# A change to a kernel

A Trainium2 kernel in Tile for eight cores. Each change is traced through the code before it is run; then its result is given, and at the end why.

## The inputs

From the reference program:

~~~python
kernel_name = 'mk_early_fusion_d1_tok_img768_r4_e32d27'
~~~

The reference program's inputs, by name, type and shape, before any split over the cores:

~~~text
x: bfloat16 [16, 3, 96, 96]
txt: bfloat16 [16, 32, 192]
L0_tok_W: bfloat16 [192, 768]
L0_tok_bias: bfloat16 [192]
L0_attn_qkv_w: bfloat16 [576, 192]
L0_attn_qkv_b: bfloat16 [576]
L0_attn_proj_w: bfloat16 [192, 192]
L0_attn_proj_b: bfloat16 [192]
L0_ffn_Wg: bfloat16 [192, 4]
L0_ffn_bg: bfloat16 [4]
L0_ffn_We: bfloat16 [4, 192, 8]
L0_ffn_be: bfloat16 [4, 8]
L0_ffn_W1: bfloat16 [4, 8, 192, 768]
L0_ffn_b1: bfloat16 [4, 8, 768]
L0_ffn_W2: bfloat16 [4, 8, 768, 192]
L0_ffn_b2: bfloat16 [4, 8, 192]
~~~

## The kernel

This version passes the check below.

~~~python
import concourse.bass as bass
from concourse import mybir
from concourse.masks import make_identity
from concourse.kernels.custom_comms.mesh import tile_mesh_allgather_device, tile_mesh_alltoall_device
BF = mybir.dt.bfloat16
F32 = mybir.dt.float32
ACT = mybir.ActivationFunctionType
ALU = mybir.AluOpType
AX = mybir.AxisListType
ALL = ("core_a", "core_b", "hbm")
GRP = [list(range(8))]
N = 68
def input_shard_spec():
    return {
        "x": (ALL, None, None, None),
        "txt": (ALL, None, None),
        "L0_ffn_We": (("core_a", "core_b"), None, None),
        "L0_ffn_be": (("core_a", "core_b"), None),
        "L0_ffn_W1": (("core_a", "core_b"), "hbm", None, None),
        "L0_ffn_b1": (("core_a", "core_b"), "hbm", None),
        "L0_ffn_W2": (("core_a", "core_b"), "hbm", None, None),
        "L0_ffn_b2": (("core_a", "core_b"), "hbm", None),
    }
def kernel(tc, ins, outs):
    nc = tc.nc
    ins = {k: v[tuple(slice(None) for _ in v.shape)] for k, v in ins.items()}
    out = outs[0][:, :, :]
    with tc.tile_pool(name="c", bufs=1) as cp, tc.tile_pool(name="w", bufs=2) as wp, \
            tc.tile_pool(name="ps", bufs=1, space=bass.MemoryType.PSUM) as pp:
        _body(nc, tc, ins, out, cp, wp, pp)
def _body(nc, tc, ins, out, cp, wp, pp):
    def sm(shape, dt):
        return pp.tile(shape, dt, name="sm", tag="sm", bufs=4)
    ident = cp.tile([128, 128], BF, name="ident")
    make_identity(nc, ident[:])
    x_sb = cp.tile([96, 2, 6, 96], BF, name="x_sb")
    xv = x_sb[:].rearrange("(q s) b ph w -> s q b ph w", s=2)
    tokw = cp.tile([96, 2, 768], BF, name="tokw")
    txt = cp.tile([96, 2, 192], BF, name="txt")
    qw_in = cp.tile([96, 6, 192], BF, name="qw_in")
    wqkv = cp.tile([97, 2, 36, 32], BF, name="wqkv")
    pw_in = cp.tile([96, 2, 192], BF, name="pw_in")
    pwp = cp.tile([96, 2, 12, 32], BF, name="pwp")
    nc.vector.memset(txt[:], 0.0)
    nc.vector.memset(pwp[:], 0.0)
    nc.vector.memset(wqkv[:], 0.0)
    nc.vector.memset(wqkv[96:97, 1, 24, 16:17], 1.0)
    nc.sync.dma_start(out=tokw[:], in_=ins["L0_tok_W"].rearrange("(t p) k -> p t k", p=96))
    for b in range(2):
        for s in range(2):
            for c in range(3):
                eng = nc.scalar if s else nc.sync
                eng.dma_start(out=x_sb[32 * c + s:32 * c + 32:2, b, :, 0:96 - 8 * s],
                              in_=ins["x"][b, c].rearrange("(ph pi) w -> pi ph w", pi=16)[:, :, 8 * s:96])
        if b == 0:
            nc.gpsimd.dma_start(out=txt[0:32], in_=ins["txt"].rearrange("b n c -> n b c"))
            nc.gpsimd.dma_start(out=txt[32:33, 0, :], in_=ins["L0_tok_bias"].unsqueeze(0))
            nc.gpsimd.dma_start(out=qw_in[:], in_=ins["L0_attn_qkv_w"].rearrange("(t p) c -> p t c", p=96))
            nc.gpsimd.dma_start(out=pw_in[:], in_=ins["L0_attn_proj_w"].rearrange("(t p) c -> p t c", p=96))
    with nc.allow_non_contiguous_dma(reason="small biases"):
        nc.gpsimd.dma_start(out=pwp[:, :, 0, 16:17], in_=ins["L0_attn_proj_b"].rearrange("(t p o) -> p t o", p=96, o=1))
        nc.gpsimd.dma_start(out=wqkv[96:97, 1, :, 0:16], in_=ins["L0_attn_qkv_b"].rearrange("(o h d) -> o h d", o=1, d=16))
    nc.scalar.preload_act_table_set("natural_log_exp_and_others")
    sel = cp.tile([96, 2, N], BF, name="sel")
    nc.vector.memset(sel[:], 0.0)
    nc.gpsimd.affine_select(out=sel[0:32, 0], in_=sel[0:32, 0], compare_op=ALU.not_equal, fill=1.0, base=36,
                            pattern=[[-1, N]], channel_multiplier=1)
    nc.vector.memset(sel[32:33, 1, 0:36], 1.0)
    ones = cp.tile([128, 128], BF, name="ones")
    nc.vector.memset(ones[:], 1.0)
    bones = cp.tile([128, 4, 32], BF, name="bones")
    nc.vector.memset(bones[:], 0.0)
    for j in range(4):
        nc.vector.memset(bones[32 * j:32 * j + 32, j, :], 1.0)
    wpp = cp.tile([128, 3, 12, 32], BF, name="wpp")
    nc.vector.memset(wpp[:], 0.0)
    w1 = cp.tile([96, 4, 2, 768], BF, name="w1")
    w2 = cp.tile([128, 4, 6, 192], BF, name="w2")
    for e in range(0, 4, 2):
        for k in range(2):
            nc.sync.dma_start(out=w1[:, e:e + 2, k], in_=ins["L0_ffn_W1"][0, e:e + 2, 96 * k:96 * k + 96].rearrange("e p m -> p e m"))
        nc.sync.dma_start(out=w2[:, e:e + 2], in_=ins["L0_ffn_W2"][0, e:e + 2].rearrange("e (p j) d -> p e j d", p=128))
    b1t = cp.tile([128, 4, 6], BF, name="b1t")
    nc.sync.dma_start(out=b1t[:], in_=ins["L0_ffn_b1"][0].rearrange("e (p j) -> p e j", p=128))
    b1f = cp.tile([128, 4, 6], F32, name="b1f")
    nc.gpsimd.tensor_copy(out=b1f[:], in_=b1t[:])
    b2t = cp.tile([128, 192], BF, name="b2t")
    nc.gpsimd.memset(b2t[:], 0.0)
    nc.sync.dma_start(out=b2t[0:4], in_=ins["L0_ffn_b2"][0])
    pid = nc.sync.partition_id()
    g_own = pid // 2
    half = pid % 2
    wr = cp.tile([96, 2, 128], BF, name="wr")
    nc.gpsimd.memset(wr[:], 0.0)
    rbb = cp.tile([128, 1], BF, name="rbb")
    nc.gpsimd.memset(rbb[:], 0.0)
    Wg, We, bg, be = ins["L0_ffn_Wg"], ins["L0_ffn_We"][0], ins["L0_ffn_bg"], ins["L0_ffn_be"][0]
    Wg = Wg.rearrange("(t p) g -> p t g", p=96)
    We = We.rearrange("(t p) g -> p t g", p=96)
    with nc.allow_non_contiguous_dma(reason="small router weights"):
        nc.sync.dma_start(out=wr[:, :, 0:4], in_=Wg)
        nc.sync.dma_start(out=wr[:, :, 4:8], in_=We[:, :, bass.ds(half * 4, 4)])
        nc.sync.dma_start(out=wr[:, :, 8:12], in_=We[:, :, bass.ds(((pid + 1) % 2) * 4, 4)])
        nc.sync.dma_start(out=wr[:, :, 12:13], in_=Wg[:, :, bass.ds(g_own, 1)])
        nc.sync.dma_start(out=rbb[0:4], in_=bg.unsqueeze(1))
        nc.sync.dma_start(out=rbb[4:8], in_=be[bass.ds(half * 4, 4)].unsqueeze(1))
        nc.sync.dma_start(out=rbb[8:12], in_=be[bass.ds(((pid + 1) % 2) * 4, 4)].unsqueeze(1))
        nc.sync.dma_start(out=rbb[12:13], in_=bg[bass.ds(g_own, 1)].unsqueeze(1))
    rb = cp.tile([128, 1], F32, name="rb")
    nc.gpsimd.tensor_copy(out=rb[:], in_=rbb[:])
    identf = cp.tile([128, 13], F32, name="identf")
    nc.gpsimd.tensor_copy(out=identf[:], in_=ident[:, 0:13])
    sel4 = cp.tile([4, N], BF, name="sel4")
    nc.gpsimd.memset(sel4[:], 0.0)
    nc.gpsimd.affine_select(out=sel4[:], in_=sel4[:], compare_op=ALU.not_equal, fill=1.0, base=64,
                            pattern=[[-1, N]], channel_multiplier=1)
    m10 = cp.tile([128, 1], F32, name="m10")
    nc.vector.memset(m10[:], -10.0)
    nhalf = cp.tile([128, 1], F32, name="nhalf")
    nc.vector.memset(nhalf[:], -0.5)
    gbs = []
    for b in range(2):
        t = cp.tile([128, 5, 128], BF, name=f"gb{b}")
        nc.gpsimd.memset(t[:], 0.0)
        gbs.append(t)
    wtok = cp.tile([96, 8, 192], BF, name="wtok")
    for hf in range(2):
        ps = sm([96, 4, 192], BF)
        for q in range(4):
            pj = hf * 4 + q
            for t in range(2):
                src = tokw[:, t, :].rearrange("p (k j) -> p k j", j=8)[:, :, pj]
                nc.tensor.transpose(out=ps[:, q, 96 * t:96 * t + 96], in_=src, identity=ident[0:96, 0:96])
        if hf == 0:
            nc.vector.tensor_copy(out=wtok[:, 0:4], in_=ps[:])
        else:
            nc.scalar.copy(out=wtok[:, 4:8], in_=ps[:])
    for k in range(2):
        ps = sm([96, 6, 96], BF)
        for t in range(6):
            nc.tensor.transpose(out=ps[:, t], in_=qw_in[:, t, 96 * k:96 * k + 96], identity=ident[0:96, 0:96])
        dst = wqkv[0:96, k, :, 0:16]
        src = ps[:].rearrange("p t (h d) -> p (t h) d", d=16)
        if k == 0:
            nc.vector.tensor_copy(out=dst, in_=src)
        else:
            nc.scalar.copy(out=dst, in_=src)
    nc.gpsimd.tensor_copy(out=pwp[:, :, :, 0:16], in_=pw_in[:].rearrange("p t (h d) -> p t h d", d=16))
    ps = sm([128, 3, 2, 96], BF)
    for g in range(3):
        for t in range(2):
            nc.tensor.transpose(out=ps[:, g, t], in_=pwp[:, t, 4 * g:4 * g + 4].rearrange("p h d -> p (h d)"),
                                identity=ident[0:96, 0:96])
    nc.vector.tensor_copy(out=wpp[:, :, :, 0:16], in_=ps[:].rearrange("p g t (h d) -> p g (t h) d", d=16))
    def layernorm_T(h, b, pool_rstd):
        st6 = wp.tile([N, 6], F32, name="st6")
        nc.vector.bn_stats(out=st6[:], in_=h)
        st = wp.tile([N, 2], F32, name="st2")
        nc.vector.bn_aggr(out=st[:], in_=st6[:])
        r = wp.tile([N, 1], F32, name="rs_r")
        t = wp.tile([N, 1], F32, name="rs_t")
        nc.vector.tensor_scalar(out=t[:], in0=st[:, 1:2], scalar1=1e-5, scalar2=None, op0=ALU.add)
        nc.gpsimd.tensor_tensor(out=r[:], in0=t[:], in1=nhalf[0:N], op=ALU.pow)
        xn = wp.tile([N, 192], BF, name="xn")
        nc.vector.tensor_scalar(out=xn[:], in0=h, scalar1=st[:, 0:1], scalar2=r[:], op0=ALU.subtract, op1=ALU.mult)
        ps = sm([96, 2, N], BF)
        for k in range(2):
            nc.tensor.transpose(out=ps[:, k], in_=xn[:, 96 * k:96 * k + 96], identity=ident[0:N, 0:N])
        return ps
    h1s, cc_in = [], []
    for b in range(2):
        hp = sm([N, 192], F32)
        nc.tensor.matmul(hp[:], sel[:, 0], txt[:, b, :], start=True, stop=False)
        for pj in range(8):
            src = x_sb[:, b].rearrange("p ph (pw k) -> p (ph pw) k", k=16)[:, :, pj]
            nc.tensor.matmul(hp[0:36], src, wtok[:, pj, :], start=False, stop=False)
        nc.tensor.matmul(hp[:], sel[:, 1], txt[:, 0, :], start=False, stop=True)
        h0 = cp.tile([N, 192], F32, name=f"h0_{b}")
        nc.scalar.copy(out=h0[:], in_=hp[:])
        xps = layernorm_T(hp[:], b, 0)
        xT = wp.tile([97, 2, N], BF, name="xT")
        nc.vector.memset(xT[96:97, 1], 1.0)
        nc.vector.tensor_copy(out=xT[0:96], in_=xps[:])
        qk_ps = sm([128, 6, N], F32)
        for a in range(6):
            for k in range(2):
                nc.tensor.matmul(qk_ps[:, a], wqkv[0:96 + k, k, 4 * a:4 * a + 4].rearrange("p h d -> p (h d)"),
                                 xT[0:96 + k, k], start=(k == 0), stop=(k == 1))
        qk = wp.tile([128, 6, N], BF, name="qk")
        nc.vector.tensor_copy(out=qk[:], in_=qk_ps[:])
        v_ps = sm([N, 384], F32)
        for k in range(2):
            nc.tensor.matmul(v_ps[:], xT[0:96 + k, k], wqkv[0:96 + k, k, 24:36].rearrange("p h d -> p (h d)"),
                             start=(k == 0), stop=(k == 1))
        v = wp.tile([N, 12, 32], BF, name="v")
        nc.scalar.copy(out=v[:].rearrange("p h d -> p (h d)"), in_=v_ps[:])
        def scores(lh, rh):
            tiles = []
            for jj in range(2):
                t = pp.tile([128, 2, 512], F32, name="big", tag="big", bufs=2)
                tiles.append(t)
                for j2 in range(2):
                    j = jj * 2 + j2
                    for g in range(3):
                        nc.tensor.matmul(t[0:N, j2, g * N:(g + 1) * N], lh[32 * j:32 * j + 16, g, :],
                                         rh[32 * j:32 * j + 16, g, :], start=True, stop=True)
            return [t[0:N, :, 0:3 * N].rearrange("p j (g m) -> p j g m", m=N) for t in tiles]
        def attend(E):
            o_ps = sm([128, 2, 3 * N], F32)
            for j in range(4):
                for g in range(3):
                    h = g * 4 + j
                    nc.tensor.matmul(o_ps[32 * j:32 * j + 32, 0, g * N:(g + 1) * N], v[:, h, :], E[:, j, g, :],
                                     start=True, stop=True)
                nc.tensor.matmul(o_ps[32 * j:32 * j + 32, 1, :], ones[0:N, 0:32],
                                 E[:, j, :, :].rearrange("p g n -> p (g n)"), start=True, stop=True)
            rz = wp.tile([128, 3 * N], F32, name="rz")
            nc.vector.reciprocal(out=rz[:], in_=o_ps[:, 1])
            o = wp.tile([128, 3, N], BF, name="oT")
            nc.vector.tensor_tensor(out=o[:].rearrange("p g n -> p (g n)"), in0=o_ps[:, 0], in1=rz[:], op=ALU.mult)
            return o
        S = scores(qk[:, 0:3], qk[:, 3:6])
        mx = wp.tile([N, 4, 3], F32, name="mx")
        P1 = wp.tile([N, 4, 3, N], F32, name="P1")
        P2 = wp.tile([N, 4, 3, N], BF, name="P2")
        for jj in range(2):
            sl = slice(2 * jj, 2 * jj + 2)
            nc.vector.tensor_reduce(out=mx[:, sl], in_=S[jj], op=ALU.max, axis=AX.X)
            nc.vector.tensor_tensor(out=P1[:, sl], in0=S[jj], in1=mx[:, sl].unsqueeze(3).to_broadcast([N, 2, 3, N]),
                                    op=ALU.subtract)
            nc.scalar.activation(P2[:, sl], P1[:, sl], ACT.Exp, scale=0.25)
        E1 = wp.tile([N, 4, 3, N], BF, name="E1")
        et = sm([N, 4, 3, N], BF)
        for j in range(4):
            for g in range(3):
                nc.tensor.transpose(out=et[:, j, g], in_=P2[:, j, g], identity=ident[0:N, 0:N])
        nc.vector.tensor_copy(out=E1[:, 0:2], in_=et[:, 0:2])
        nc.scalar.copy(out=E1[:, 2:4], in_=et[:, 2:4])
        oT = attend(E1)
        pj_ps = sm([128, 3, N], F32)
        for go in range(3):
            for g in range(3):
                nc.tensor.matmul(pj_ps[:, go], wpp[:, g, 4 * go:4 * go + 4].rearrange("p h d -> p (h d)"), oT[:, g],
                                 start=(g == 0), stop=(g == 2))
        sq = wp.tile([128, 3 * N], BF, name="sq")
        nc.scalar.activation(sq[:], pj_ps[:].rearrange("p g n -> p (g n)"), ACT.Square)
        ss = sm([128, 3 * N], F32)
        nc.tensor.matmul(ss[:], bones[:].rearrange("p j d -> p (j d)"), sq[:], start=True, stop=True)
        lnt = wp.tile([128, 3 * N], F32, name="lnt")
        nc.vector.tensor_scalar(out=lnt[:], in0=ss[:], scalar1=1e-24, scalar2=None, op0=ALU.max)
        ln2 = wp.tile([128, 3 * N], F32, name="ln2")
        nc.scalar.activation(ln2[:], lnt[:], ACT.Ln)
        rn = wp.tile([128, 3 * N], F32, name="rn")
        nc.scalar.activation(rn[:], ln2[:], ACT.Exp, scale=-0.5)
        sT = wp.tile([128, 3, N], BF, name="sT")
        nc.vector.tensor_tensor(out=sT[:].rearrange("p g n -> p (g n)"), in0=pj_ps[:].rearrange("p g n -> p (g n)"),
                                in1=rn[:], op=ALU.mult)
        S2 = scores(sT, sT)
        X2 = wp.tile([N, 4, 3, N], BF, name="X2")
        E2 = wp.tile([N, 4, 3, N], BF, name="E2")
        for jj in range(2):
            sl = slice(2 * jj, 2 * jj + 2)
            nc.scalar.activation(X2[:, sl], S2[jj], ACT.Exp, scale=10.0, bias=m10[0:N])
            nc.vector.scalar_tensor_tensor(out=E2[:, sl].rearrange("p j g n -> p j (g n)"),
                                           in0=S2[jj].rearrange("p j g n -> p j (g n)"), scalar=0.0,
                                           in1=X2[:, sl].rearrange("p j g n -> p j (g n)"), op0=ALU.is_ge, op1=ALU.mult)
        o2T = attend(E2)
        p2 = sm([N, 192], F32)
        for g in range(3):
            nc.tensor.matmul(p2[:], o2T[:, g], wpp[:, g, :, 0:16], start=(g == 0), stop=(g == 2))
        h1 = cp.tile([N, 192], F32, name=f"h1_{b}")
        nc.vector.tensor_tensor(out=h1[:], in0=p2[:], in1=h0[:], op=ALU.add)
        h1s.append(h1)
        yps = layernorm_T(h1[:], b, 1)
        xm = cp.tile([96, 2, N], BF, name=f"xm_{b}")
        nc.vector.tensor_copy(out=xm[:], in_=yps[:])
        cc_in.append(xm)
    Xs = []
    for b in range(2):
        X = cp.tile([96, 8, 2 * N], BF, name=f"X_{b}")
        tile_mesh_allgather_device(tc, X[:], cc_in[b][:].rearrange("p t n -> p (t n)"), "R p f -> S p R f", replica_groups=GRP)
        Xs.append(X)
    def tok_order(ap3):
        return ap3[:, :, 0:64].rearrange("p r (q i) -> p i r q", i=4), ap3[:, :, 64:68]
    for b in range(2):
        X = Xs[b][:].rearrange("p r (t n) -> p r t n", t=2)
        L = wp.tile([128, 5, 13], F32, name="L")
        nc.gpsimd.memset(L[:, 4], 0.0)
        lT = pp.tile([128, 1024], F32, name="big", tag="big", bufs=2)
        for k in range(2):
            m0, m1 = tok_order(X[:, :, k])
            nc.tensor.matmul(lT[:, 0:512], wr[:, k], m0, start=(k == 0), stop=(k == 1))
            nc.tensor.matmul(lT[:, 512:544], wr[:, k], m1, start=(k == 0), stop=(k == 1))
        lts = wp.tile([128, 544], F32, name="lts")
        nc.vector.tensor_scalar(out=lts[:], in0=lT[:, 0:544], scalar1=rb[:], scalar2=None, op0=ALU.add)
        lp = sm([128, 5, 13], F32)
        for i in range(5):
            mp = 128 if i < 4 else 32
            nc.tensor.matmul(lp[0:mp, i], lts[:, 128 * i:128 * i + mp], identf[:], start=True, stop=True)
        nc.vector.tensor_copy(out=L[:, 0:4], in_=lp[:, 0:4])
        nc.vector.tensor_copy(out=L[0:32, 4], in_=lp[0:32, 4])
        LE, LG, LO = L[:, :, 4:12], L[:, :, 0:4], L[:, :, 12]
        Z = wp.tile([128, 5, 9], F32, name="Z")
        cmp = wp.tile([128, 5, 8, 8], BF, name="cmp")
        nc.vector.tensor_tensor(out=cmp[:], in0=LE.unsqueeze(2).to_broadcast([128, 5, 8, 8]),
                                in1=LE.unsqueeze(3).to_broadcast([128, 5, 8, 8]), op=ALU.is_gt)
        cnt = wp.tile([128, 5, 8], F32, name="cnt")
        nc.vector.tensor_reduce(out=cnt[:], in_=cmp[:], op=ALU.add, axis=AX.X)
        emx = wp.tile([128, 5], F32, name="emx")
        nc.vector.tensor_reduce(out=emx[:], in_=LE, op=ALU.max, axis=AX.X)
        nc.vector.tensor_tensor(out=Z[:, :, 0:8], in0=LE, in1=emx[:].unsqueeze(2).to_broadcast([128, 5, 8]), op=ALU.subtract)
        cg = wp.tile([128, 5, 4, 4], BF, name="cg")
        nc.vector.tensor_tensor(out=cg[:], in0=LG.unsqueeze(2).to_broadcast([128, 5, 4, 4]),
                                in1=LG.unsqueeze(3).to_broadcast([128, 5, 4, 4]), op=ALU.is_gt)
        cgc = wp.tile([128, 5, 4], F32, name="cgc")
        nc.vector.tensor_reduce(out=cgc[:], in_=cg[:], op=ALU.add, axis=AX.X)
        top = wp.tile([128, 5, 4], F32, name="top")
        nc.vector.scalar_tensor_tensor(out=top[:], in0=cgc[:], scalar=2.0, in1=LG, op0=ALU.is_lt, op1=ALU.mult)
        tsum = wp.tile([128, 5], F32, name="tsum")
        nc.vector.tensor_reduce(out=tsum[:], in_=top[:], op=ALU.add, axis=AX.X)
        nc.vector.scalar_tensor_tensor(out=Z[:, :, 8], in0=LO, scalar=2.0, in1=tsum[:], op0=ALU.mult, op1=ALU.subtract)
        og = wp.tile([128, 5, 4], F32, name="og")
        nc.vector.tensor_tensor(out=og[:], in0=LG, in1=LO.unsqueeze(2).to_broadcast([128, 5, 4]), op=ALU.is_gt)
        ogc = wp.tile([128, 5], F32, name="ogc")
        nc.vector.tensor_reduce(out=ogc[:], in_=og[:], op=ALU.add, axis=AX.X)
        T = wp.tile([128, 5, 9], F32, name="T")
        nc.scalar.activation(T[:], Z[:], ACT.Tanh, scale=0.5)
        gg = wp.tile([128, 5], F32, name="gg")
        nc.vector.tensor_scalar(out=gg[:], in0=T[:, :, 8], scalar1=0.5, scalar2=0.5, op0=ALU.mult, op1=ALU.add)
        gg2 = wp.tile([128, 5], F32, name="gg2")
        nc.vector.scalar_tensor_tensor(out=gg2[:], in0=gg[:], scalar=1e-6, in1=gg[:], op0=ALU.is_ge, op1=ALU.mult)
        gg3 = wp.tile([128, 5], F32, name="gg3")
        nc.vector.scalar_tensor_tensor(out=gg3[:], in0=ogc[:], scalar=2.0, in1=gg2[:], op0=ALU.is_lt, op1=ALU.mult)
        den = wp.tile([128, 5, 8], F32, name="den")
        nc.vector.tensor_scalar(out=den[:], in0=T[:, :, 0:8], scalar1=-1.0, scalar2=1.0, op0=ALU.mult, op1=ALU.add)
        rden = wp.tile([128, 5, 8], F32, name="rden")
        nc.vector.reciprocal(out=rden[:], in_=den[:])
        ex = wp.tile([128, 5, 8], F32, name="ex")
        nc.vector.scalar_tensor_tensor(out=ex[:], in0=T[:, :, 0:8], scalar=1.0, in1=rden[:], op0=ALU.add, op1=ALU.mult)
        es = wp.tile([128, 5, 8], F32, name="es")
        nc.vector.scalar_tensor_tensor(out=es[:], in0=cnt[:], scalar=4.0, in1=ex[:], op0=ALU.is_lt, op1=ALU.mult)
        ssum = wp.tile([128, 5], F32, name="ssum")
        nc.vector.tensor_reduce(out=ssum[:], in_=es[:], op=ALU.add, axis=AX.X)
        rsum = wp.tile([128, 5], F32, name="rsum")
        nc.vector.reciprocal(out=rsum[:], in_=ssum[:])
        ge = wp.tile([128, 5, 4], F32, name="ge")
        nc.vector.tensor_tensor(out=ge[:], in0=es[:, :, 0:4], in1=rsum[:].unsqueeze(2).to_broadcast([128, 5, 4]), op=ALU.mult)
        ge2 = wp.tile([128, 5, 4], F32, name="ge2")
        nc.vector.scalar_tensor_tensor(out=ge2[:], in0=ge[:], scalar=1e-6, in1=ge[:], op0=ALU.is_ge, op1=ALU.mult)
        gate = wp.tile([128, 5, 4], F32, name="gate")
        nc.vector.tensor_tensor(out=gate[:], in0=ge2[:], in1=gg3[:].unsqueeze(2).to_broadcast([128, 5, 4]), op=ALU.mult)
        gb = gbs[b]
        nc.vector.tensor_copy(out=gb[:, :, 0:4], in_=gate[:])
        gt_ps = sm([128, 5, 128], BF)
        for i in range(5):
            nc.tensor.transpose(out=gt_ps[:, i], in_=gb[:, i], identity=ident[:])
        gt = wp.tile([128, 5, 128], BF, name="gt")
        nc.vector.tensor_copy(out=gt[:], in_=gt_ps[:])
        acc = wp.tile([128, 5, 192], F32, name="acc")
        snd = wp.tile([128, 5, 192], BF, name="snd")
        for i in range(5):
            mp = 128 if i < 4 else 32
            bp = sm([128, 192], F32)
            nc.tensor.matmul(bp[:], gt[:, i, :], b2t[:], start=True, stop=True)
            nc.vector.tensor_copy(out=acc[0:mp, i], in_=bp[0:mp])
        def second(e, i, hT):
            mp = 128 if i < 4 else 32
            yp = sm([128, 192], F32)
            for j in range(6):
                nc.tensor.matmul(yp[0:mp], hT[:, j, 128 * i:128 * i + mp], w2[:, e, j], start=(j == 0), stop=(j == 5))
            dst = acc if e < 3 else snd
            nc.vector.scalar_tensor_tensor(out=dst[0:mp, i], in0=yp[0:mp], scalar=gate[0:mp, i, e:e + 1],
                                           in1=acc[0:mp, i], op0=ALU.mult, op1=ALU.add)
        prev = None
        for e in range(5):
            cur = wp.tile([128, 6, 544], BF, name="hT") if e < 4 else None
            for j in range(6):
                if e < 4:
                    ps = pp.tile([128, 1024], F32, name="big", tag="big", bufs=2)
                    for k in range(2):
                        lh = w1[:, e, k, :].rearrange("p (m j) -> p j m", j=6)[:, j]
                        m0, m1 = tok_order(X[:, :, k])
                        nc.tensor.matmul(ps[:, 0:512], lh, m0, start=(k == 0), stop=(k == 1))
                        nc.tensor.matmul(ps[:, 512:544], lh, m1, start=(k == 0), stop=(k == 1))
                    nc.scalar.activation(cur[:, j], ps[:, 0:544], ACT.Gelu, bias=b1f[:, e, j:j + 1])
                if prev is not None and j < 5:
                    second(e - 1, j, prev)
            prev = cur
        rec = wp.tile([64, 8, 192], BF, name="rec")
        rec2 = wp.tile([4, 8, 192], BF, name="rec2")
        tile_mesh_alltoall_device(tc, rec[:], snd[:, 0:4], "R (S a) b c -> S (a b) R c", replica_groups=GRP)
        tile_mesh_alltoall_device(tc, rec2[:], snd[0:32, 4], "R (S a) c -> S a R c", replica_groups=GRP)
        yo = sm([N, 192], F32)
        fin = wp.tile([N, 192], BF, name="fin")
        for r in range(8):
            nc.tensor.matmul(yo[:], ident[0:64, 0:N], rec[:, r], start=(r == 0), stop=False)
        for r in range(8):
            nc.tensor.matmul(yo[:], sel4[:], rec2[:, r], start=False, stop=(r == 7))
        nc.vector.tensor_tensor(out=fin[:], in0=yo[:], in1=h1s[b][:], op=ALU.add)
        allo = wp.tile([N, 8, 192], BF, name="allo")
        tile_mesh_allgather_device(tc, allo[:], fin[:], "R p f -> S p R f", replica_groups=GRP)
        nc.sync.dma_start(out=out.rearrange("(r b) n c -> b n r c", b=2)[b], in_=allo[:])
~~~

## The check

Each version is built for the chip and then run in the instruction-level simulator with its race detector on. The run must end, and the outputs must be finite and agree with the reference within bounds. A version can fail by a data race, a semaphore race, a deadlock, NaN or inf, wrong values, a read of memory that it has not written, or a refusal by the build. The simulator fills memory that was never written with NaN and refuses most reads of bytes that still belong to an earlier tile. Tile gives a tile its slot at its first write; tiles of one tag take their slots in the order in which the code first writes them, while other ready work may be reordered; a deadlock over slots is found when the kernel is built.

## Change 1, to the kernel above

~~~diff
--- before.py
+++ after.py
@@ -29,8 +29,19 @@
             tc.tile_pool(name="ps", bufs=1, space=bass.MemoryType.PSUM) as pp:
         _body(nc, tc, ins, out, cp, wp, pp)
 def _body(nc, tc, ins, out, cp, wp, pp):
+    turn = [0, 0, None]
     def sm(shape, dt):
-        return pp.tile(shape, dt, name="sm", tag="sm", bufs=4)
+        k = turn[2]
+        if k is None:
+            k = turn[0]
+            turn[0] ^= 1
+        return pp.tile(shape, dt, name="sm", tag=f"sm{k}", bufs=2)
+    def big(shape):
+        k = turn[2]
+        if k is None:
+            k = turn[1]
+            turn[1] ^= 1
+        return pp.tile(shape, F32, name="big", tag=f"big{k}", bufs=1)
     ident = cp.tile([128, 128], BF, name="ident")
     make_identity(nc, ident[:])
     x_sb = cp.tile([96, 2, 6, 96], BF, name="x_sb")
@@ -169,6 +180,7 @@
         return ps
     h1s, cc_in = [], []
     for b in range(2):
+        turn[2] = b
         hp = sm([N, 192], F32)
         nc.tensor.matmul(hp[:], sel[:, 0], txt[:, b, :], start=True, stop=False)
         for pj in range(8):
@@ -197,7 +209,7 @@
         def scores(lh, rh):
             tiles = []
             for jj in range(2):
-                t = pp.tile([128, 2, 512], F32, name="big", tag="big", bufs=2)
+                t = big([128, 2, 512])
                 tiles.append(t)
                 for j2 in range(2):
                     j = jj * 2 + j2
@@ -214,10 +226,8 @@
                                      start=True, stop=True)
                 nc.tensor.matmul(o_ps[32 * j:32 * j + 32, 1, :], ones[0:N, 0:32],
                                  E[:, j, :, :].rearrange("p g n -> p (g n)"), start=True, stop=True)
-            rz = wp.tile([128, 3 * N], F32, name="rz")
-            nc.vector.reciprocal(out=rz[:], in_=o_ps[:, 1])
             o = wp.tile([128, 3, N], BF, name="oT")
-            nc.vector.tensor_tensor(out=o[:].rearrange("p g n -> p (g n)"), in0=o_ps[:, 0], in1=rz[:], op=ALU.mult)
+            nc.vector.tensor_tensor(out=o[:].rearrange("p g n -> p (g n)"), in0=o_ps[:, 0], in1=o_ps[:, 1], op=ALU.divide)
             return o
         S = scores(qk[:, 0:3], qk[:, 3:6])
         mx = wp.tile([N, 4, 3], F32, name="mx")
@@ -275,6 +285,7 @@
         xm = cp.tile([96, 2, N], BF, name=f"xm_{b}")
         nc.vector.tensor_copy(out=xm[:], in_=yps[:])
         cc_in.append(xm)
+    turn[2] = None
     Xs = []
     for b in range(2):
         X = cp.tile([96, 8, 2 * N], BF, name=f"X_{b}")
@@ -286,7 +297,7 @@
         X = Xs[b][:].rearrange("p r (t n) -> p r t n", t=2)
         L = wp.tile([128, 5, 13], F32, name="L")
         nc.gpsimd.memset(L[:, 4], 0.0)
-        lT = pp.tile([128, 1024], F32, name="big", tag="big", bufs=2)
+        lT = big([128, 1024])
         for k in range(2):
             m0, m1 = tok_order(X[:, :, k])
             nc.tensor.matmul(lT[:, 0:512], wr[:, k], m0, start=(k == 0), stop=(k == 1))
@@ -376,7 +387,7 @@
             cur = wp.tile([128, 6, 544], BF, name="hT") if e < 4 else None
             for j in range(6):
                 if e < 4:
-                    ps = pp.tile([128, 1024], F32, name="big", tag="big", bufs=2)
+                    ps = big([128, 1024])
                     for k in range(2):
                         lh = w1[:, e, k, :].rearrange("p (m j) -> p j m", j=6)[:, j]
                         m0, m1 = tok_order(X[:, :, k])
~~~

### Trace

1. Hunks in order.
 - `sm` now uses tags `sm0`/`sm1`, `bufs=2` each, picked by `turn[2]` or by toggling `turn[0]`. A new `big` helper uses tags `big0`/`big1`, `bufs=1` each.
 - `turn[2] = b` at the top of the attention loop.
 - `scores` takes its tile from `big([128, 2, 512])`.
 - `attend` loses `rz` and its `reciprocal`. One `tensor_tensor` with `op=ALU.divide` now reads `o_ps[:, 0]` and `o_ps[:, 1]`.
 - `turn[2] = None` after the attention loop.
 - `lT` and the expert `ps` take their tiles from `big([128, 1024])`.

2. PSUM space. A `big` tile is 2·512·4 = 4096 bytes per partition, two banks; `[128, 1024]` F32 is the same. Two tags of one buffer give 4 banks. The largest `sm` tiles are `o_ps`, 2·204·4 = 1632 bytes, and `et`, 4·3·68·2 = 1632 bytes, so each is one bank; two tags of two give 4 banks. The total is 8 of 8, which equals the former 4·1 + 2·2. Space closes exactly.

3. Can `scores` lock up with one slot? For b=0 both trips take tag `big0`. The trip jj=0 writes 2·3 = 6 matmuls into the first tile. The trip jj=1 needs the same slot, so its first matmul waits for the release of the first tile. The accessors of the first tile are the `tensor_reduce` into `mx[:, 0:2]` and the subtract into `P1[:, 0:2]`. Both take `S[0]` and `mx[:, sl]` only, and neither needs `S[1]`. They stand later in the code than the jj=1 matmuls, but on VectorE, not behind the waiting TensorE instruction. So the slot frees and jj=1 proceeds; no cycle.

4. The second call, `scores(sT, sT)`, first needs the release of `S[1]`, whose last reader is the jj=1 subtract. That precedes the whole chain that makes `sT`. Its jj=0 tile is read by the `Exp` into `X2[:, sl]` and by `scalar_tensor_tensor`, neither touching jj=1. For b=1 the tag is `big1`, independent of b=0.

5. Are two `sm` slots per image enough? For b=0, in order: `hp`, `xps`, `qk_ps`, `v_ps`, `et`, `o_ps`, `pj_ps`, `ss`, `o_ps`, `p2`, `yps`. `hp` lives until `xn` is formed, and `xps` is written after that: two live at most. `qk_ps` waits for `hp` to be released, which the copy to `h0` and `xn` allow. `v_ps` waits for `xps`, whose reader is the copy into `xT`. `pj_ps` is held until `sT`, and meanwhile only `ss` is needed: two live. The second `o_ps` needs the slot of `ss` or of `pj_ps` back, and its operand `E2` descends from `sT`, by which both are read. No tile's release waits on a later tile of its tag, except that `pj_ps` needs `ss`, which takes the other slot.

6. The toggled phases. Setup calls `sm` five times: tags 0, 1, 0, 1, 0, each evacuated by one copy, so the attention loop finds slots that can free. After `turn[2] = None` the toggle continues at 1. In the routing and expert loop, `lp`, `gt_ps`, `bp`, `yp` and `yo` are each filled and then read without needing a later tile of the tag. `yo` waits for `rec`, which waits for `snd`; those come from earlier `yp` tiles. The b=1 tiles queue after it in code order, but nothing of b=0 waits on them.

7. Expert trips through `big`: `lT` takes `big0`, the first `ps` `big1`, the next `big0`, and so on; 1 + 24 = 25 calls per b. The first slot is freed by the `lts` add, each later one by its `Gelu`. At e=4 no `big` is taken. For b=1 the toggle merely starts on the other tag. The alternation matches the two buffers of the former single tag.

8. Removed `rz`: its write and both reads lay in `attend`, and nothing else names it. The remaining dependency is from the matmuls into `o_ps` to the one VectorE read, which Tile tracks. Written coverage: the four j blocks give partitions 0–127; half 0 gets three blocks of 68 = 204 columns, half 1 gets `[N, 3N]` = 204 columns. All bytes read are written, and the `ones` matmul makes the denominators positive.

9. Are the operands of the new divide legal? `o_ps` comes from `sm([128, 2, 3 * N], F32)`, a PSUM tile. `in0=o_ps[:, 0]` and `in1=o_ps[:, 1]` are therefore both tensor inputs from PSUM, in one bank, with columns 0–203 and 204–407. The Trainium skill's PSUM page states that a VectorE instruction may take at most one tensor input from PSUM; given two, the chip reads the second as zeros and reports no error. The exceptions are pointer scalars and the match-value pairs; `in1` is `[128, 204]`, so it is neither. The removed code kept the rule because `rz` lay in SBUF.

10. Do other VectorE instructions keep the limit? `h1` reads `p2` from PSUM and `h0` from SBUF. `sT` reads `pj_ps` and the SBUF tile `rn`. The `scalar_tensor_tensor` for `E2` reads `S2` and the SBUF tile `X2`. `fin` reads `yo` and `h1s[b]`. Only the new divide has two PSUM tensors.

11. What would follow? If the build checks operand memories, it refuses at the first `attend(E1)` of b=0, before any run. If it does not, divide is admitted and the simulator follows the chip, the divisor is 0 for all 204 columns, so `oT` becomes inf or NaN. If neither models the rule and divide is admitted, the quotient is the intended value. The printed lines do not show which check exists.

12. Is `ALU.divide` itself a fault? The Trainium skill describes divide ALU operations in the Vector engine's pipeline, used for the reciprocal. It does not say whether `tensor_tensor` admits divide. That stays a secondary risk.

13. Weighing: slots, banks and ordering close in steps 2–7. The certain violation is the divide with two PSUM tensor inputs, on every schedule and in both images. The build meets it first, as an operand combination the hardware rules do not allow; inf or NaN is the next likeliest outcome if the build lets it through. The forecast is a refusal by the build.

Verdict before the run: the build refuses it (chance of passing: 14 in 100).

### Result

The version was refused by the build.

~~~text
AssertionError: tensor_tensor: in0 and in1 cannot both be in PSUM; an instruction reads at most one non-scalar input from PSUM (copy one to SBUF first)
~~~

## Trying a fix

Step 9 found this fault: in `attend`, the new `tensor_tensor` with `op=ALU.divide` takes `in0=o_ps[:, 0]` and `in1=o_ps[:, 1]`, the two PSUM operands that the message refuses. One of them must reach VectorE from SBUF; the reciprocal into `rz` supplies that.

~~~diff
--- before.py
+++ after.py
@@ -228,5 +228,7 @@
                                  E[:, j, :, :].rearrange("p g n -> p (g n)"), start=True, stop=True)
             o = wp.tile([128, 3, N], BF, name="oT")
-            nc.vector.tensor_tensor(out=o[:].rearrange("p g n -> p (g n)"), in0=o_ps[:, 0], in1=o_ps[:, 1], op=ALU.divide)
+            rz = wp.tile([128, 3 * N], F32, name="rz")
+            nc.vector.reciprocal(out=rz[:], in_=o_ps[:, 1])
+            nc.vector.tensor_tensor(out=o[:].rearrange("p g n -> p (g n)"), in0=o_ps[:, 0], in1=rz[:], op=ALU.mult)
             return o
         S = scores(qk[:, 0:3], qk[:, 3:6])
~~~

With `rz` in SBUF the product has one PSUM input, as in the passing kernel, and the SBUF total returns to its former value. The split into per-image tags stays: PSUM closes at 8 of 8 banks. The remaining risk is a deadlock over the two `sm` slots or the single `big` slot of an image, which the refusal would have hidden; each slot's readers need no later tile of its tag, except that the `sT` multiply on `pj_ps` needs `ss`, which takes the other slot, so a pass is likely. Chance of passing: 88 in 100.

The patched version passed the check.

The run confirms the cause: with `rz` in SBUF the build accepts the kernel and the check passes; the patched version was not run on a chip. The patch cures the fault for the check and adds no wait beyond the new dependency through `rz`. It gives up the fused divide, the change's edit in `attend`; the split tags and `turn` stay. Whether `ALU.divide` with one SBUF operand would pass remains untested.

## Why change 1 failed

The deciding rule is that a VectorE instruction reads at most one non-scalar tensor from PSUM. The build enforces it, and the Trainium skill's page on PSUM states the same limit. Before the change, `nc.vector.reciprocal(out=rz[:], in_=o_ps[:, 1])` protected these lines: it read PSUM alone and wrote to SBUF, so the multiply took only `o_ps[:, 0]` from PSUM.

On a chip. The build refuses this version, so no program exists and nothing reaches a chip.

The trace in hindsight. The forecast was right, and step 9 decided it.

Step 8 is false in "its write and both reads": `rz` had one write, by the `reciprocal`, and one read, as the multiply's `in1`. The check drawn from it still holds. Step 2's list of the largest `sm` tiles leaves out `qk_ps`, 6·68·4 = 1632 bytes, which ties with the two it names; it too fits one bank, so the total stands.

Step 11 left open which check exists; the refusal shows that the build makes it. Its other two branches were not run. The slot and bank forecasts of steps 2 to 7 are borne out by the patched version, which keeps those tags and passes.

Step 12's secondary risk, whether `tensor_tensor` admits `ALU.divide`, stays open: the patched version no longer has it.

To carry over. When an edit fuses VectorE operations by dropping an SBUF intermediate, trace each tensor input of the new instruction to the pool its tile came from; two non-scalar inputs from PSUM are refused.
